# Finishing the last image's routing, table and scatter in step NB instead of step NB + 1, across all compute engines

A Trainium2 kernel in raw Bass, reviewed for correctness before it was run.

## The reference

~~~python
import numpy as np
import jax
import jax.numpy as jnp
def _softmax(x, axis=-1):
    return jax.nn.softmax(x, axis=axis)
def _gelu(x):
    return jax.nn.gelu(x, approximate=True)
def _silu(x):
    return jax.nn.silu(x)
def _sigmoid(x):
    return jax.nn.sigmoid(x)
def _layernorm(x, axis=-1, eps=1e-05):
    m = jnp.mean(x, axis=axis, keepdims=True)
    v = jnp.var(x, axis=axis, keepdims=True)
    return (x - m) / jnp.sqrt(v + eps)
def _scatter_add(tgt, idx, src, axis=0):
    return tgt.at[idx].add(src)
def _segment_sum(src, seg, n):
    return jax.ops.segment_sum(src, seg, n)
kernel_name = 'mk_vit_tower_postln_d1_tok_img256_r4_6442ec'
def setup_inputs(seed: int=0):
    np.random.seed(seed)
    _w = jnp.asarray
    def _rec_inputs():
        import jax
        import jax.numpy as jnp
        _rk = jax.random.key(seed)
        x = -0.000395706 + 0.999959 * jax.random.normal(jax.random.fold_in(_rk, 1), (32, 1, 224, 224), jnp.float32)
        return x
    x = _rec_inputs()
    def _L0_tok_setup():
        import jax, jax.numpy as jnp
        import numpy as np
        IMAGE_SIZE = 224
        PATCH_SIZE = 7
        EMBED_DIM = 64
        NUM_PATCHES = (IMAGE_SIZE // PATCH_SIZE) ** 2
        PATCH_DIM = PATCH_SIZE ** 2
        key = jax.random.key(seed)
        kx, kw, kb, kp = jax.random.split(key, 4)
        x = jax.random.normal(kx, (64, 1, IMAGE_SIZE, IMAGE_SIZE), dtype=jnp.float32)
        bound = 1.0 / np.sqrt(PATCH_DIM)
        W = jax.random.uniform(kw, (EMBED_DIM, PATCH_DIM), minval=-bound, maxval=bound, dtype=jnp.float32)
        b = jax.random.uniform(kb, (EMBED_DIM,), minval=-bound, maxval=bound, dtype=jnp.float32)
        pos = jax.random.uniform(kp, (1, NUM_PATCHES, EMBED_DIM), dtype=jnp.float32)
        return {'x': x, 'W': W, 'b': b, 'pos': pos}
    _L0_tok_all = _L0_tok_setup()
    _L0_tok_in = {k: v for k, v in _L0_tok_all.items() if k in ('W', 'b', 'pos')}
    del _L0_tok_all
    def _L0_attn_setup():
        import jax, jax.numpy as jnp
        import numpy as np
        import math
        B, S, D = (4, 1024, 64)
        key = jax.random.key(seed)
        ks = jax.random.split(key, 9)
        s = 1.0 / math.sqrt(D)
        return {'src': jax.random.normal(ks[0], (B, S, D), dtype=jnp.float32), 'Wq': jax.random.normal(ks[1], (D, D), dtype=jnp.float32) * s, 'bq': jax.random.normal(ks[2], (D,), dtype=jnp.float32) * s, 'Wk': jax.random.normal(ks[3], (D, D), dtype=jnp.float32) * s, 'bk': jax.random.normal(ks[4], (D,), dtype=jnp.float32) * s, 'Wv': jax.random.normal(ks[5], (D, D), dtype=jnp.float32) * s, 'bv': jax.random.normal(ks[6], (D,), dtype=jnp.float32) * s, 'Wo': jax.random.normal(ks[7], (D, D), dtype=jnp.float32) * s, 'bo': jax.random.normal(ks[8], (D,), dtype=jnp.float32) * s}
    _L0_attn_all = _L0_attn_setup()
    _L0_attn_in = {k: v for k, v in _L0_attn_all.items() if k in ('Wq', 'bq', 'Wk', 'bk', 'Wv', 'bv', 'Wo', 'bo')}
    del _L0_attn_all
    def _L0_ffn_setup():
        import math
        import jax, jax.numpy as jnp
        import numpy as np
        CAPACITY_FACTOR = 1.25
        key = jax.random.key(seed)
        ks = jax.random.split(key, 5)
        B, L, D, F, E = (8, 2048, 64, 256, 8)
        h = jax.random.normal(ks[0], (B, L, D), dtype=jnp.float32)
        gate_w = jax.random.normal(ks[1], (D, E), dtype=jnp.float32) * 0.02
        gate_b = jnp.zeros((E,), dtype=jnp.float32)
        w1 = jax.random.normal(ks[2], (E, D, F), dtype=jnp.float32) * (1.0 / math.sqrt(D))
        b1 = jnp.zeros((E, F), dtype=jnp.float32)
        w2 = jax.random.normal(ks[3], (E, F, D), dtype=jnp.float32) * (1.0 / math.sqrt(F))
        b2 = jnp.zeros((E, D), dtype=jnp.float32)
        return {'h': h, 'gate_w': gate_w, 'gate_b': gate_b, 'w1': w1, 'b1': b1, 'w2': w2, 'b2': b2}
    _L0_ffn_all = _L0_ffn_setup()
    _L0_ffn_in = {k: v for k, v in _L0_ffn_all.items() if k in ('gate_w', 'gate_b', 'w1', 'b1', 'w2', 'b2')}
    del _L0_ffn_all
    return {'x': x, 'L0_tok_W': _L0_tok_in['W'], 'L0_tok_b': _L0_tok_in['b'], 'L0_tok_pos': _L0_tok_in['pos'], 'L0_attn_Wq': _L0_attn_in['Wq'], 'L0_attn_bq': _L0_attn_in['bq'], 'L0_attn_Wk': _L0_attn_in['Wk'], 'L0_attn_bk': _L0_attn_in['bk'], 'L0_attn_Wv': _L0_attn_in['Wv'], 'L0_attn_bv': _L0_attn_in['bv'], 'L0_attn_Wo': _L0_attn_in['Wo'], 'L0_attn_bo': _L0_attn_in['bo'], 'L0_ffn_gate_w': _L0_ffn_in['gate_w'], 'L0_ffn_gate_b': _L0_ffn_in['gate_b'], 'L0_ffn_w1': _L0_ffn_in['w1'], 'L0_ffn_b1': _L0_ffn_in['b1'], 'L0_ffn_w2': _L0_ffn_in['w2'], 'L0_ffn_b2': _L0_ffn_in['b2']}
def reference(x, L0_tok_W, L0_tok_b, L0_tok_pos, L0_attn_Wq, L0_attn_bq, L0_attn_Wk, L0_attn_bk, L0_attn_Wv, L0_attn_bv, L0_attn_Wo, L0_attn_bo, L0_ffn_gate_w, L0_ffn_gate_b, L0_ffn_w1, L0_ffn_b1, L0_ffn_w2, L0_ffn_b2):
    import jax
    import jax.numpy as jnp
    def _L0_tok_ref(x, W, b, pos):
        import jax, jax.numpy as jnp
        import numpy as np
        IMAGE_SIZE = 224
        PATCH_SIZE = 7
        EMBED_DIM = 64
        NUM_PATCHES = (IMAGE_SIZE // PATCH_SIZE) ** 2
        PATCH_DIM = PATCH_SIZE ** 2
        B = x.shape[0]
        p = PATCH_SIZE
        n = IMAGE_SIZE // p
        patches = x.reshape(B, n, p, n, p).transpose(0, 1, 3, 2, 4).reshape(B, n * n, p * p)
        out = jnp.einsum('bnd,ed->bne', patches, W) + b + pos
        return out
    def _L0_attn_ref(src, Wq, bq, Wk, bk, Wv, bv, Wo, bo):
        import jax, jax.numpy as jnp
        import numpy as np
        import math
        B, S, D = (4, 1024, 64)
        q = src @ Wq.T + bq
        k = src @ Wk.T + bk
        v = src @ Wv.T + bv
        row_mask = (q[:, :, 0] != 0) & (k[:, :, 0] != 0)
        mask = row_mask[:, :, None]
        scale = 1.0 / math.sqrt(D)
        scores = jnp.einsum('bid,bjd->bij', q, k) * scale
        scores = jnp.where(mask, scores, jnp.float32(-1000000000.0))
        prob = jax.nn.softmax(scores, axis=-1)
        prob = jnp.where(mask, prob, 0.0)
        out = jnp.einsum('bij,bjd->bid', prob, v)
        return out @ Wo.T + bo
    def _L0_ffn_ref(h, gate_w, gate_b, w1, b1, w2, b2):
        import math
        import jax, jax.numpy as jnp
        import numpy as np
        CAPACITY_FACTOR = 1.25
        B, L, D = h.shape
        E = gate_w.shape[1]
        T = B * L
        C = max(1, math.ceil(CAPACITY_FACTOR * T / E))
        x = h.reshape(T, D)
        logits = x @ gate_w + gate_b
        probs = jax.nn.softmax(logits, axis=-1)
        idx = jnp.argmax(probs, axis=-1)
        prb = jnp.take_along_axis(probs, idx[:, None], axis=1)[:, 0]
        one_hot = jax.nn.one_hot(idx, E, dtype=jnp.float32)
        pos = (jnp.cumsum(one_hot, axis=0) * one_hot).sum(-1).astype(jnp.int32) - 1
        kept = pos < C
        pos_safe = jnp.where(kept, pos, C)
        buf = jnp.zeros((E, C, D), dtype=h.dtype).at[idx, pos_safe].set(x, mode='drop')
        hmid = jax.nn.relu(jnp.einsum('ecd,edf->ecf', buf, w1) + b1[:, None, :])
        ybuf = jnp.einsum('ecf,efd->ecd', hmid, w2) + b2[:, None, :]
        pos_g = jnp.minimum(pos, C - 1)
        y_tok = ybuf[idx, pos_g] * (prb * kept)[:, None]
        y = y_tok.reshape(B, L, D)
        y = jnp.nan_to_num(y, nan=0.0, posinf=10000.0, neginf=-10000.0)
        return y
    h = _L0_tok_ref(x, L0_tok_W, L0_tok_b, L0_tok_pos)
    h = _layernorm(h + _L0_attn_ref(h, L0_attn_Wq, L0_attn_bq, L0_attn_Wk, L0_attn_bk, L0_attn_Wv, L0_attn_bv, L0_attn_Wo, L0_attn_bo), axis=-1)
    h = _layernorm(h + _L0_ffn_ref(h, L0_ffn_gate_w, L0_ffn_gate_b, L0_ffn_w1, L0_ffn_b1, L0_ffn_w2, L0_ffn_b2), axis=-1)
    return h
_drawn_inputs = setup_inputs
def setup_inputs(seed=0):
    import zlib
    import numpy as np
    out = dict(_drawn_inputs(seed))
    spreads = {'L0_ffn_gate_b': (0.0, 0.1), 'L0_ffn_b1': (0.0, 0.8), 'L0_ffn_b2': (0.0, 0.8)}
    factors = {'L0_attn_bq': 4.446, 'L0_attn_bk': 8.0}
    for name, (base, spread) in spreads.items():
        noise = np.random.default_rng([zlib.crc32(name.encode()), seed]).standard_normal(out[name].shape)
        drawn = base * np.exp(spread * noise) if base else spread * noise
        out[name] = jnp.asarray(drawn.astype(out[name].dtype))
    for name, factor in factors.items():
        out[name] = (out[name] * factor).astype(out[name].dtype)
    return out
~~~

## The kernel before

This version passed the check below.

Parts that the change does not touch are left out, as marked.

~~~python
from contextlib import ExitStack
import numpy as np
import concourse.bass as bass
from concourse import mybir
F32 = mybir.dt.float32
F32R = mybir.dt.float32r
BF16 = mybir.dt.bfloat16
U32 = mybir.dt.uint32
ALU = mybir.AluOpType
ACT = mybir.ActivationFunctionType
AX = mybir.AxisListType
NB = 32
S = 1024
D = 64
PATCH = 49
P = 128
NT = S // P
T = NB * S
E = 8
FF = 256
CAP = -(-5 * T // (4 * E))
EPS = 1e-5
FAR = float(1 << 20)
FMAX = 3.4028235e38
ROW = D + 2
KTOK = D + 1 + PATCH
KA = D + 1
CG = D + E
GH = CG + 2
GP = D - 1 + GH
GT = CG + 1
HALF = 512
HB = FF // P
W1C = FF + 1
W2C = HB * D + HB
UNIT = 256
UT = UNIT // P
PAIRS = 2
CT = PAIRS * UT
REGION = T + UNIT
DUMMY = E * REGION
SLOTS = DUMMY + UNIT
BIG = float(1 << 19)
PACK = 1 << 19
NC = (NB * S // UNIT + E) // 4
HOST = [*range(6, NB + 1)]
INSIDE = len(HOST)
# ... lines 48 to 54 left out
IMAGE = [image_of(c) for c in range(NC)]
TABLES = sorted(set(IMAGE))
TAKEN = [4 * IMAGE.count(n) for n in TABLES]
STARTS = [sum(TAKEN[:i]) for i in range(len(TABLES))]
UNITS = sum(TAKEN)
LEFT = max(TAKEN)
LAST = IMAGE.index(NB - 1)
NBUF = 5
NOUT = 4
WIDE = (P, P, 1, E, E, NT, E, E * E, LEFT, E, E + 1)
DEEP = (KTOK, D, D, D, E, 1, KA)
def build(nc, x, posT, wqk, wide, deep, w, out):
    slots = nc.dram_tensor("slots", (SLOTS, ROW), F32, kind="Internal").ap()
    with ExitStack() as ctx:
        def sb(name, shape, dt=F32):
            return ctx.enter_context(nc.sbuf_tensor(name, shape, dt))
        def ps(name, shape):
            return ctx.enter_context(nc.psum_tensor(name, shape, F32))
        def sem(name):
            return ctx.enter_context(nc.semaphore(name))
# ... lines 75 to 215 left out
        def turned_back(c):
            return back_place(c).rearrange("p (j u d) -> p u j d", j=CT, d=D)
        w_loaded = sem("w_loaded")
        x_loaded = [sem(f"x_loaded{i}") for i in range(2)]
# ... lines 220 to 251 left out
        vs_ready = sem("vs_ready")
        rstd_ready = sem("rstd_ready")
        gap_ready = sem("gap_ready")
        ex_ready = sem("ex_ready")
# ... lines 256 to 283 left out
        pool_step = sem("pool_step")
        last_sd_ready = sem("last_sd_ready")
        last_rows_ready = sem("last_rows_ready")
        POOL_SET = 2
        GS = 13
        NW = 4
        def of_parity(n, p, per):
            return (per // 2) * n + per - (per // 2) * p
        def run_windows(step, rounds):
            for b in range(-2, NB + 2):
                step(b, b % 6, lambda k: (b + k) // 3, lambda k: 0 <= b + k < NB)
            rounds()
        def chunk_of(b):
            return HOST.index(b) if b in HOST else None
        def max_place(n, j):
            return p_st if isinstance(n, int) and n == 0 and j % 2 else p_sm
        def projected(n, r):
            return p_u if n == 0 and r == 0 else p_misc
        def after(eng, s, value):
            if not isinstance(value, int) or value > 0:
# ... lines 304 to 310 left out
        PS = 2
        block = ctx.enter_context(nc.Block())
        @block.sync
        def _(sp):
# ... lines 315 to 328 left out
            def load_chunk(c):
                r = c % NBUF
                sp.wait_ge(table_ready, TABLES.index(IMAGE[c]) + 1)
                at, e = [], []
                for u in range(2 * PAIRS):
# ... lines 334 to 350 left out
            def step(b, c, third, has):
# ... lines 352 to 365 left out
                if has(4):
                    sp.wait_ge(xl_ready, b + 4)
                    sp.wait_ge(w_loaded, 16 * NW)
                    sp.dma_start(xr[KA:KTOK, :], x[b + 4, :, :]).then_inc(raw_loaded, 16)
                if chunk_of(b + 1) is not None:
                    load_chunk(chunk_of(b + 1))
                if has(3) and has(0):
                    load_patches(b + 3, 1 - par)
# ... lines 374 to 384 left out
            for r in range(NOUT):
                missing = 16 * UT if r == (NC - 1) % NOUT else 0
                sp.wait_ge(b_scattered[r], 16 * NT * len(range(r, NC, NOUT)) - missing)
        @block.tensor
        def _(pe):
# ... lines 390 to 404 left out
            def qk_product(n, p):
# ... lines 406 to 408 left out
                after(pe, v_ready, 2 * n - 2)
                if chunk_of(n - 3) is not None:
                    pe.wait_ge(b_yT_ready, chunk_of(n - 3) + 1)
                for w, part in ((w_qkh, xh), (w_qkh, xl), (w_qkl, xh)):
                    for a in range(2):
# ... lines 414 to 416 left out
            def project(n, p, r, qk_next):
                if r == 0:
# ... lines 419 to 421 left out
                    after(pe, t_ready, n - 1)
                    if chunk_of(n - 1) is not None:
                        pe.wait_ge(b_xT_ready, chunk_of(n - 1) + 1)
                    if chunk_of(n - 2) is not None:
                        pe.wait_ge(b_p_ready, chunk_of(n - 2) + 1)
                elif n == 0:
                    pe.wait_ge(lo_ready, 2)
                else:
                    pe.wait_ge(v_ready, 2 * n + 1)
                    if chunk_of(n - 1) is not None:
                        pe.wait_ge(b_relu, 2 * PAIRS * HB * (chunk_of(n - 1) + 1))
                for j in range(4):
                    t = 4 * r + j
# ... lines 435 to 437 left out
            def max_scores(n, t, nth, j):
                if j == 0:
                    pe.wait_ge(spread_qk[t], 64 * nth + 64)
                    after(pe, shift_ready, n)
                    after(pe, pos_read, n - 2)
                after(pe, max_done, j - 1 if isinstance(n, int) and n == 0 else NT * n + j)
                for a, keys in ((0, sK[t]), (1, hi[n % 2])):
                    h = slice(a * D, (a + 1) * D)
# ... lines 446 to 476 left out
            def turn_sums(n, qk_next):
                pe.wait_ge(u_ready, n + 1)
                if qk_next:
                    pe.wait_ge(lo_ready, n + 4)
                else:
                    after(pe, v_ready, 2 * min(n + 2, NB))
                    if chunk_of(n) is not None:
                        pe.wait_ge(b_yT_ready, chunk_of(n) + 1)
                for j in range(NT):
                    last = pe.matmul(p_misc[:, j // 4, (j % 4) * GT:(j % 4 + 1) * GT],
                                     uu[:, j * P:(j + 1) * P], w_j[:, :], start=True, stop=True)
                last.then_inc(turn_done, 1)
            def rows_turn(c):
# ... lines 490 to 494 left out
                elif c == INSIDE:
                    pe.wait_ge(exp_done, NT * NB)
                else:
                    pe.wait_ge(b_xT_ready, c)
                for j in range(CT):
# ... lines 500 to 529 left out
            def down(c):
# ... lines 531 to 537 left out
                    pe.wait_ge(b_yT_ready, c)
                for v in range(PAIRS):
                    for f in range(HB):
                        for u in range(2):
                            last = pe.matmul(place[u * D:(u + 1) * D, v * UNIT:(v + 1) * UNIT],
                                             b_w[:, r, v, u, W1C + f * D:W1C + (f + 1) * D], b_h[:, f, u, v, :],
                                             start=(f == 0), stop=(f == HB - 1))
                last.then_inc(b_y_done, 1)
            def positions(n):
                pe.wait_ge(oh_ready, n + 1)
                after(pe, tail_g, GS * n)
                pe.wait_ge(max_done, NT * min(n + 3, NB) if isinstance(n, int) else NT * n + 3 * NT)
                if n in TABLES:
                    pe.matmul(p_cnt, ones16[:, :], acc[:, :], start=True, stop=False)
                    pe.matmul(p_cnt, ones16[:, :], ohs[:, :], start=False, stop=True)
                pe.matmul(p_pos, ones16[:, :], per_column(acc[:, :], E), start=True, stop=False)
                for j in range(NT):
                    pe.matmul(p_pos[:, j:NT, :], id16[:, :],
                              oh[:, j, :].unsqueeze(1).broadcast_to([P, NT - j, E]),
                              start=False, stop=False, skip_group_check=j > 0)
                pe.matmul(p_pos, strict16[:, :], per_column(ohs[:, :], E), start=False, stop=True)\
                    .then_inc(pos_done, 1)
            def step(b, c, third, has):
                par = c % 2
                q = 1 - par
                if has(0):
                    max_turn(b, par)
                if has(-2):
                    positions(b - 2)
                if b == -1:
                    project(0, q, 0, True)
                if has(2):
                    qk_product(b + 2, par)
                for k in range(NT):
                    if has(0):
                        scores(b, par, c % 3, k)
                    if has(-1):
                        if k == 0:
                            weighted_sum(b - 1, q, 3)
                        if k == 1:
                            turn_sums(b - 1, has(2))
                    if k == 2 and has(0):
                        weighted_sum(b, par, 0, (0,))
                    m, back = chunk_of(b), chunk_of(b - 1)
                    if m is not None and k == 2:
                        rows_turn(m)
                    if back is not None and b <= NB and k == 2:
                        pe.wait_ge(t_ready, min(b, NB))
                        turn_back(back)
                    if m is not None and k in (4, 5):
                        up(m, k - 4)
                    if m is not None and k == 7:
                        down(m)
                    if has(1):
                        max_scores(b + 1, (c + 1) % 3, third(1), k)
                        if k == 6 or k == 3 and b >= 0:
                            project(b + 1, q, k // 6, has(2))
                    if has(0):
                        if k == 2:
                            weighted_sum(b, par, 0, (1,))
                        if k in (4, 5):
                            weighted_sum(b, par, 1, (k - 4,))
                        if k == 7:
                            weighted_sum(b, par, 2)
            def rounds():
                rows_turn(INSIDE)
                for c in range(INSIDE, NC):
                    up(c, 0)
                    if c == INSIDE:
                        pe.wait_ge(exp_done, NT * NB)
                    turn_back(c - 1)
                    up(c, 1)
                    if c + 1 < NC:
                        rows_turn(c + 1)
                    down(c)
                turn_back(NC - 1)
            run_windows(step, rounds)
        @block.scalar
        def _(act):
# ... lines 617 to 648 left out
            def u_copy(n):
                act.wait_ge(pv_done, 4 * n + 4)
                after(act, turn_done, n)
                act.activation(uu[:, :], flat(p_u), ACT.Copy).then_inc(u_ready, 1)
            def square(n):
                act.wait_ge(uc_ready, n + 1)
                after(act, vs_ready, n)
                act.activation(sq[:, :, :], uc[:, :, 0:D], ACT.Square).then_inc(sq_ready, 1)
            def last_deviation():
                act.wait_ge(vs_ready, NB)
                act.activation(sd[:, :], vs[:, :], ACT.Sqrt, bias=b_eps[:, 0:1], scale=1.0 / D)\
                    .then_inc(last_sd_ready, 1)
            def gate_exp(n):
                act.wait_ge(gap_ready, n + 1)
# ... lines 663 to 698 left out
                act.wait_ge(b_c_ready, c + 1)
                if c >= 1:
                    act.wait_ge(b_vs_ready, c)
                act.activation(b_sq[:, :, :], b_c[:, :, :], ACT.Square).then_inc(b_sq_ready, 1)
            def deviation(c):
                act.wait_ge(b_vs_ready, c + 1)
                if c >= 1:
                    act.wait_ge(b_rs_ready, c)
                act.activation(b_sd[:, :], b_vs[:, :], ACT.Sqrt, bias=b_eps[:, 0:1], scale=1.0 / D)\
                    .then_inc(b_sd_ready, 1)
            def step(b, c, third, has):
                par = c % 2
                q = 1 - par
                m, back, done = chunk_of(b), chunk_of(b - 1), chunk_of(b - 2)
                if has(2):
                    qk_high(b + 2, par, c % 3, third(0))
                if m is not None:
                    rows_beside(m)
                for k in range(NT):
                    if k == 1 and has(-1):
                        u_copy(b - 1)
                    if k == 1 and has(3):
                        split_high(b + 3)
                    if done is not None and b <= NB and k == 2:
                        deviation(done)
                    if has(0):
                        exponent(b, k)
                    if m is not None and k == 2:
                        xT_copy(m)
                    if k == 5 and b == NB:
                        last_deviation()
                    if m is not None and k in (4, 5):
                        rectify(m, k - 4)
                    if k == 3 and has(-1):
                        square(b - 1)
                    if k == 7 and has(-1):
                        gate_exp(b - 1)
                    if k in (3, 6) and has(1):
                        v_copy(b + 1, q, k // 6)
                if m is not None:
                    sums_copy(m)
                if back is not None and b <= NB:
                    squares(back)
            def rounds():
                rows_beside(INSIDE)
                xT_copy(INSIDE)
                for c in range(INSIDE, NC):
                    deviation(c - 2)
                    rectify(c, 0)
                    if c + 1 < NC:
                        rows_beside(c + 1)
                    rectify(c, 1)
                    if c + 1 < NC:
                        xT_copy(c + 1)
                    sums_copy(c)
                    squares(c - 1)
                deviation(NC - 2)
                squares(NC - 1)
                deviation(NC - 1)
            run_windows(step, rounds)
        @block.vector
        def _(dve):
            links = [1]
# ... lines 762 to 835 left out
            TS = 3
            def attend(n, p):
                def step(i, ins):
                    ins.then_inc(tail_v, 1)
# ... lines 840 to 842 left out
                after(dve, uc_ready, n)
                dve.reciprocal(rs[:, :].rearrange("p (a t) -> p a t", a=2), turned[:, :, :, GT - 1])
                step(1, dve.tensor_scalar(kz[:, :], hh[:, p, :, GH - 1], 0.0, None, ALU.not_equal))
                step(2, dve.scalar_tensor_tensor(out=mk[:, :], in0=hh[:, p, :, GH - 2], scalar=0.0,
                                                 in1=kz[:, :], op0=ALU.not_equal, op1=ALU.mult))
                step(3, dve.tensor_tensor(rm[:, :], rs[:, :], mk[:, :], ALU.mult))
                dve.tensor_tensor(four(tt[:, :, :]), turned[:, :, :, 0:CG],
                                  four(per_token(rm[:, :], CG)), ALU.mult).then_inc(t_ready, 1)
            def last_residual():
                dve.wait_ge(t_ready, NB)
                dve.wait_ge(pool_step, PS * (NB - 1))
                dve.wait_ge(sq_ready, NB - 1)
                dve.tensor_tensor(uc[:, :, :], tt[:, :, :], hh[:, (NB - 1) % 2, :, 0:CG], ALU.add)\
                    .then_inc(uc_ready, 1)
            def last_rows():
                p = (NB - 1) % 2
                dve.wait_ge(scattered[p], of_parity(NB - 3, p, 16 * NT))
                dve.tensor_tensor(rows[:, p, :, 0:D], uc[:, :, 0:D], per_token(rstd[:, :], D), ALU.mult)
                dve.tensor_scalar(rows[:, p, :, D + 1], rows[:, p, :, D + 1], float(2 * S), None, ALU.add)\
                    .then_inc(last_rows_ready, 1)
            def sum_squares(n):
                dve.wait_ge(sq_ready, n + 1)
                after(dve, rstd_ready, n)
                dve.tensor_reduce(vs[:, :], sq[:, :, :], AX.X, ALU.add).then_inc(vs_ready, 1)
            def gate_step(n, i, ins):
                ins.then_inc(tail_g, 1)
                dve.wait_ge(tail_g, GS * n + i)
            def gate_logits(n):
                dve.wait_ge(rstd_ready, n + 1)
                gate_step(n, 1, dve.tensor_tensor(lg[:, :, :], uc[:, :, D:CG],
                                                  per_token(rstd[:, :], E), ALU.mult))
                gate_step(n, 2, dve.tensor_tensor(lb[:, :, :], lg[:, :, :],
                                                  per_column(c_gb[:, :], E), ALU.add))
                gate_step(n, 3, dve.tensor_reduce(lm[:, :], lb[:, :, :], AX.X, ALU.max))
            def gate_gaps(n):
                after(dve, ex_ready, n)
                dve.tensor_tensor(ld[:, :, :], lb[:, :, :], per_token(lm[:, :], E), ALU.subtract)\
# ... lines 880 to 884 left out
                gate_step(n, 5, dve.tensor_reduce(pm[:, :], pri[:, :, :], AX.X, ALU.max))
            def gate_choice(n):
                gate_step(n, 6, dve.tensor_tensor(oh[:, :, :], pri[:, :, :], per_token(pm[:, :], E),
                                                  ALU.is_equal))
                with nc.allow_low_precision("counts up to 8"):
                    dve.tensor_reduce(ohs[:, :], oh[:, :, :].rearrange("p j e -> p e j"), AX.X, ALU.add)\
                        .then_inc(oh_ready, 1)
            def probability(n, p):
                dve.wait_ge(ex_ready, n + 1)
                gate_step(n, 7, dve.tensor_reduce(se[:, :], ex[:, :, :], AX.X, ALU.add))
                dve.reciprocal(pr[:, :], se[:, :])
            steps = [0]
            def table(ins):
# ... lines 898 to 900 left out
            def count_rows():
                table(dve.tensor_tensor(t_cnt[:, :], p_cnt, c_base[:, :], ALU.add))
            def full_units(n):
                last = n == TABLES[-1]
                if last:
                    table(dve.tensor_scalar(t_up[:, :], t_cnt[:, :], float(UNIT - 1), None, ALU.add))
                ends = t_up if last else t_cnt
                table(dve.tensor_scalar(t_f[:, :], ends[:, :], -UNIT, None, ALU.bitwise_and))
                table(dve.tensor_tensor(t_av[:, :], t_f[:, :], c_next[:, 0:E], ALU.subtract))
# ... lines 910 to 913 left out
                table(dve.tensor_reduce(t_c[:, 1:E + 1], t_cum[:, :, :], AX.X, ALU.add))
            def past_experts(n):
                k = TAKEN[TABLES.index(n)]
                table(dve.tensor_tensor(t_ge[:, 0:k, :], c_unit[:, 0:k].unsqueeze(2).broadcast_to([P, k, E]),
                                        per_column_e(t_c[:, 1:E + 1], k), ALU.is_ge))
                begin, end = (t_s, t_cnt) if n == TABLES[-1] else (c_next, t_f)
                table(dve.tensor_tensor(t_da[:, :], begin[:, 1:E + 1], end[:, :], ALU.subtract))
            def name_units(n):
                i = TABLES.index(n)
                k, at = TAKEN[i], STARTS[i]
                table(dve.scalar_tensor_tensor(out=t_rd[:, 0:k, :], in0=per_column_e(t_da[:, :], k), scalar=float(PACK),
# ... lines 925 to 928 left out
            def name_last(n):
                i = TABLES.index(n)
                k, at = TAKEN[i], STARTS[i]
                table(dve.tensor_reduce(t_e[:, 0:k], t_ge[:, 0:k, :], AX.X, ALU.add))
# ... lines 933 to 938 left out
                dve.scalar_tensor_tensor(out=tab[:, at:at + k], in0=t_ex[:, 0:k], scalar=float(PACK),
                                         in1=t_rc[:, 0:k], op0=ALU.mult, op1=ALU.add).then_inc(table_ready, 1)
            def take_units(n):
                rows_taken = float(UNIT * TAKEN[TABLES.index(n)])
                table(dve.tensor_scalar(t_m[:, :], t_c[:, :], rows_taken, None, ALU.min))
                table(dve.tensor_tensor(t_x[:, :], t_m[:, 1:E + 1], t_m[:, 0:E], ALU.subtract))
                table(dve.tensor_tensor(c_next[:, 0:E], c_next[:, 0:E], t_x[:, :], ALU.add))
            def slot_index(n, p):
                dve.wait_ge(pos_done, n + 1)
                if n in TABLES:
                    count_rows()
                gate_step(n, 8, dve.scalar_tensor_tensor(out=kp[:, :, :], in0=p_pos, scalar=float(CAP),
# ... lines 951 to 956 left out
                gate_step(n, 11, dve.tensor_reduce(kept[:, :], kp[:, :, :], AX.X, ALU.add))
                after(dve, scattered[p], of_parity(n - 2, p, 16 * NT) if n >= 2 else 0)
                dve.tensor_tensor(rows[:, p, :, D], kept[:, :], pr[:, :], ALU.mult).then_inc(prob_ready, 1)
                gate_step(n, 12, dve.tensor_copy(idx[:, p, :], si[:, :]))
                with nc.allow_low_precision("counts up to 256"):
                    gate_step(n, 13, dve.tensor_tensor(acc[:, :], acc[:, :], ohs[:, :], ALU.add))
            def weigh(c):
                r = c % NBUF
                dve.wait_ge(b_back_done, c + 1)
                if c >= 1:
                    dve.wait_ge(b_num_ready, c)
                dve.tensor_tensor(b_p[:, :, :].rearrange("p (u j) d -> p u j d", u=2), turned_back(c),
                                  b_in[:, r, :, :, D].unsqueeze(3).broadcast_to([P, 2, CT, D]), ALU.mult)\
                    .then_inc(b_p_ready, 1)
            def finite(c):
                dve.wait_ge(b_p_ready, c + 1)
                dve.tensor_scalar(b_fin[:, :, :], b_p[:, :, :], 0.0, 0.0, ALU.mult, ALU.is_equal)
                dve.tensor_scalar(b_pos[:, :, :], b_p[:, :, :], 0.0, 1e4, ALU.max, ALU.min)
            def to_numbers(c):
                if c >= 1:
                    dve.wait_ge(b_u_ready, c)
# ... lines 978 to 982 left out
                dve.copy_predicated(b_n[:, :, :], b_fin[:, :, :], b_p[:, :, :]).then_inc(b_num_ready, 1)
            def residual_sum(c):
                r, o = c % NBUF, c % NOUT
                dve.wait_ge(b_num_ready, c + 1)
                if c >= NOUT:
                    dve.wait_ge(b_scattered[o], 16 * NT * (c // NOUT))
                dve.tensor_copy(b_ix[:, o, :].rearrange("p (u j) -> p u j", u=2), b_in[:, r, :, :, D + 1])
                dve.tensor_tensor(b_u[:, :, :].rearrange("p (u j) d -> p u j d", u=2),
                                  b_n[:, :, :].rearrange("p (u j) d -> p u j d", u=2), b_in[:, r, :, :, 0:D], ALU.add)\
                    .then_inc(b_u_ready, 1)
                dve.wait_ge(b_u_ready, c + 1)
                dve.tensor_reduce(b_mu[:, :], b_u[:, :, :], AX.X, ALU.add).then_inc(b_mu_ready, 1)
            def centre(c):
                dve.wait_ge(b_mu_ready, c + 1)
                dve.tensor_scalar(b_mm[:, :], b_mu[:, :], 1.0 / D, None, ALU.mult).then_inc(b_mm_ready, 1)
                dve.wait_ge(b_mm_ready, c + 1)
                if c >= 1:
                    dve.wait_ge(b_o_ready, c)
                dve.tensor_tensor(b_c[:, :, :], b_u[:, :, :], per_token(b_mm[:, :], D), ALU.subtract)\
                    .then_inc(b_c_ready, 1)
            def sum_of_squares(c):
                dve.wait_ge(b_sq_ready, c + 1)
                if c >= 1:
                    dve.wait_ge(b_sd_ready, c)
                dve.tensor_reduce(b_vs[:, :], b_sq[:, :, :], AX.X, ALU.add).then_inc(b_vs_ready, 1)
            def scaled(c):
                dve.wait_ge(b_sd_ready, c + 1)
                dve.reciprocal(b_rs[:, :], b_sd[:, :]).then_inc(b_rs_ready, 1)
                dve.wait_ge(b_rs_ready, c + 1)
                dve.tensor_tensor(b_o[:, c % NOUT, :, :], b_c[:, :, :], per_token(b_rs[:, :], D), ALU.mult)\
                    .then_inc(b_o_ready, 1)
            def step(b, c, third, has):
                par = c % 2
                q = 1 - par
                m, back, done = [chunk_of(b - i) if b <= NB else None for i in range(3)]
                inside = m is not None or back is not None
                if has(0):
                    shift(b, par)
                if has(-2):
                    probability(b - 2, par)
                    slot_index(b - 2, par)
                if has(2):
                    qk_low(b + 2, par, c % 3, third(0))
                for j in range(NT):
                    if j == 1 and inside and has(-1):
                        attend(b - 1, q)
                    if back is not None and j == 2:
                        weigh(back)
                    if has(1):
                        row_max(b + 1, q, j)
                    if j == 1 and not inside and has(-1):
                        attend(b - 1, q)
                    if j == 1 and b == NB:
                        last_residual()
                    if b - 2 in TABLES[:-1]:
                        if j == 1:
                            full_units(b - 2)
                        if j == 2:
                            past_experts(b - 2)
                        if j == 3:
                            name_units(b - 2)
                        if j == 4:
                            take_units(b - 2)
                    if j == (0 if has(0) else 3) and has(3):
                        split_low(b + 3)
                    if has(-1):
                        if j == 3:
                            sum_squares(b - 1)
                        if j == 5 and b == NB:
                            dve.wait_ge(last_sd_ready, 1)
                            dve.reciprocal(rstd[:, :], sd[:, :]).then_inc(rstd_ready, 1)
                        if j == 5:
                            gate_logits(b - 1)
                        if j == 6:
                            gate_gaps(b - 1)
                        if j == 7:
                            gate_choice(b - 1)
                        if j == 7 and b == NB:
                            last_rows()
                    if done is not None:
                        if j == 0:
                            sum_of_squares(done)
                        if j == 2:
                            scaled(done)
                    if back is not None:
                        if j == 3:
                            finite(back)
                        if j == 4:
                            to_numbers(back)
                        if j == 5:
                            residual_sum(back)
                        if j == 6:
                            centre(back)
                if b - 2 == TABLES[-1]:
                    full_units(b - 2)
                    past_experts(b - 2)
                    name_last(b - 2)
            def rounds():
                for c in range(INSIDE - 1, NC):
                    sum_of_squares(c - 1)
                    weigh(c)
                    finite(c)
                    scaled(c - 1)
                    to_numbers(c)
                    residual_sum(c)
                    centre(c)
                sum_of_squares(NC - 1)
                scaled(NC - 1)
            run_windows(step, rounds)
        @block.gpsimd
        def _(pool):
            pool.memset(free[:, :, :], 0.0).then_inc(pool_set, 1)
            pool.wait_ge(pool_set, 1)
            pool.memset(free[:, :, D + 1:ROW], FAR).then_inc(pool_set, 1)
            pool.wait_ge(w_loaded, 16 * NW)
            pool.wait_ge(const_set, 2)
            for p in range(2):
                pool.tensor_scalar(rows[:, p, :, D + 1], c_tok[:, :], float((p - 2) * S), None, ALU.add)\
                    .then_inc(pool_set, 1)
            pool.wait_ge(pool_set, 4)
            def residual(n, p):
                wait_apart(pool, t_ready, n + 1)
                wait_apart(pool, v_ready, 2 * n + 2)
                wait_apart(pool, oh_ready, n)
# ... lines 1107 to 1112 left out
            def norm_root(n):
                wait_apart(pool, vs_ready, n + 1)
                counted(n, 1, pool.tensor_scalar(ve[:, :], vs[:, :], 1.0 / D, EPS, ALU.mult, ALU.add))
                pool.tensor_tensor(rstd[:, :], ve[:, :], c_half[:, :], ALU.pow).then_inc(rstd_ready, 1)
            def norm_rows(n, p):
                pool.wait_ge(rstd_ready, n + 1)
                if n >= 2:
                    pool.wait_ge(scattered[p], of_parity(n - 2, p, 16 * NT))
                pool.tensor_tensor(rows[:, p, :, 0:D], uc[:, :, 0:D], per_token(rstd[:, :], D), ALU.mult)
                counted(n, 2, pool.tensor_scalar(rows[:, p, :, D + 1], rows[:, p, :, D + 1], float(2 * S), None,
                                                 ALU.add))
            def scatter(n, p, tiles):
                if 0 in tiles:
                    wait_apart(pool, prob_ready, n + 1)
                    wait_apart(pool, tail_g, GS * n + GS)
                    if n == NB - 1:
                        pool.wait_ge(last_rows_ready, 1)
                    else:
                        wait_apart(pool, pool_step, PS * n + 2)
                for j in tiles:
                    pool.indirect_dma_start(slots, bass.IndirectOffsetOnAxis(ap=idx[:, p, j:j + 1], axis=0),
                                            rows[:, p, j, :], None, bounds_check=SLOTS - 1,
                                            oob_is_err=False).then_inc(scattered[p], 16)
            def spread_out(c, tiles=range(NT)):
                o = c % NOUT
                pool.wait_ge(b_o_ready, c + 1)
                if c == LAST and 0 in tiles:
                    for i in range(NOUT):
                        pool.wait_ge(b_scattered[i], 16 * NT * len(range(i, LAST, NOUT)))
                for j in tiles:
                    pool.indirect_dma_start(out_rows, bass.IndirectOffsetOnAxis(ap=b_ix[:, o, j:j + 1], axis=0),
                                            b_o[:, o, j, :], None, bounds_check=T - 1,
                                            oob_is_err=False).then_inc(b_scattered[o], 16)
            def step(b, c, third, has):
                par = c % 2
                full = has(0)
                done = chunk_of(b - 2) if b <= NB else None
                if done is not None:
                    if b == NB:
                        scatter(b - 2, par, range(NT))
                        spread_out(done)
                        return
                    scatter(b - 2, par, range(4))
                    residual(b - 1, 1 - par)
                    scatter(b - 2, par, range(4, NT))
                    norm_root(b - 1)
                    spread_out(done, range(5))
                    norm_rows(b - 1, 1 - par)
                    spread_out(done, range(5, NT))
                    return
                if has(-2):
                    scatter(b - 2, par, range(6 if full else 4))
                if has(-1):
                    residual(b - 1, 1 - par)
                if has(-2):
                    scatter(b - 2, par, range(6, NT) if full else range(4, 6))
                if has(-1):
                    norm_root(b - 1)
                    norm_rows(b - 1, 1 - par)
                if has(-2) and not full:
                    scatter(b - 2, par, range(6, NT))
            def rounds():
                for c in range(INSIDE - 2, NC - 1):
                    spread_out(c)
                spread_out(NC - 1, range(NT - UT))
            run_windows(step, rounds)
_INS = ["x", "posT", "wqk", "wide", "deep", "w"]
def kernel(x, L0_tok_W, L0_tok_b, L0_tok_pos, L0_attn_Wq, L0_attn_bq, L0_attn_Wk, L0_attn_bk, L0_attn_Wv,
# ... lines 1181 to 1186 left out
    def columns(a):
        return a.reshape(*a.shape[:-1], P, NT).swapaxes(-1, -2).reshape(a.shape)
    patches = np.asarray(x).reshape(NB, n, 7, n, 7).transpose(0, 2, 4, 1, 3).reshape(NB, PATCH, S)
    wq, wk = np.asarray(L0_attn_Wq), np.asarray(L0_attn_Wk)
# ... lines 1191 to 1193 left out
    def all_rows(a):
        a = np.asarray(a, f).reshape(-1)
        return np.broadcast_to(a, (P, a.size))
    first = REGION * np.arange(E) + UNIT
    sumcol = np.zeros((P, 1), f)
# ... lines 1199 to 1221 left out
    for name in _INS:
        a = np.ascontiguousarray(arrays[name])
        given[f"in_{name}"] = a
        args.append(nc.dram_tensor(f"in_{name}", a.shape, mybir.dt.from_np(a.dtype), kind="ExternalInput").ap())
    out = nc.dram_tensor("out_0", (NB, S, D), F32, kind="ExternalOutput").ap()
    build(nc, *args, out)
    r = run_bass_kernel_spmd(nc, [given], core_ids=[0])
    return r.results[0]["out_0"]
~~~

## The change

The last image's gate, slot positions, row scatter and final unit table used to run partly in step NB and partly in step NB + 1. This version brings all of it into step NB. The vector engine gets a dedicated `last_step` that runs the attention and norm chain first and postpones chunk work. Scalar, tensor and GpSimd work is reordered to match, so the final table and scatter are ready sooner for the remaining chunks.

~~~diff
--- before.py
+++ after.py
@@ -561,9 +561,9 @@
                 par = c % 2
                 q = 1 - par
                 if has(0):
                     max_turn(b, par)
-                if has(-2):
+                if has(-2) and b <= NB:
                     positions(b - 2)
                 if b == -1:
                     project(0, q, 0, True)
                 if has(2):
@@ -585,8 +585,10 @@
                         pe.wait_ge(t_ready, min(b, NB))
                         turn_back(back)
                     if m is not None and k in (4, 5):
                         up(m, k - 4)
+                    if k == 5 and b == NB:
+                        positions(NB - 1)
                     if m is not None and k == 7:
                         down(m)
                     if has(1):
                         max_scores(b + 1, (c + 1) % 3, third(1), k)
@@ -722,17 +724,18 @@
                     if done is not None and b <= NB and k == 2:
                         deviation(done)
                     if has(0):
                         exponent(b, k)
+                    if k == 2 and b == NB:
+                        square(NB - 1)
+                        last_deviation()
                     if m is not None and k == 2:
                         xT_copy(m)
-                    if k == 5 and b == NB:
-                        last_deviation()
                     if m is not None and k in (4, 5):
                         rectify(m, k - 4)
-                    if k == 3 and has(-1):
+                    if k == 3 and has(-1) and b < NB:
                         square(b - 1)
-                    if k == 7 and has(-1):
+                    if k == (4 if b == NB else 7) and has(-1):
                         gate_exp(b - 1)
                     if k in (3, 6) and has(1):
                         v_copy(b + 1, q, k // 6)
                 if m is not None:
@@ -1010,18 +1013,51 @@
                 dve.reciprocal(b_rs[:, :], b_sd[:, :]).then_inc(b_rs_ready, 1)
                 dve.wait_ge(b_rs_ready, c + 1)
                 dve.tensor_tensor(b_o[:, c % NOUT, :, :], b_c[:, :, :], per_token(b_rs[:, :], D), ALU.mult)\
                     .then_inc(b_o_ready, 1)
+            def last_step(par, back, done):
+                n = NB - 1
+                q = 1 - par
+                sum_of_squares(done)
+                attend(n, q)
+                last_residual()
+                full_units(n - 1)
+                sum_squares(n)
+                scaled(done)
+                past_experts(n - 1)
+                dve.wait_ge(last_sd_ready, 1)
+                dve.reciprocal(rstd[:, :], sd[:, :]).then_inc(rstd_ready, 1)
+                gate_logits(n)
+                gate_gaps(n)
+                gate_choice(n)
+                last_rows()
+                weigh(back)
+                name_units(n - 1)
+                take_units(n - 1)
+                probability(n, q)
+                slot_index(n, q)
+                full_units(n)
+                past_experts(n)
+                name_last(n)
+                finite(back)
+                to_numbers(back)
+                residual_sum(back)
+                centre(back)
             def step(b, c, third, has):
                 par = c % 2
                 q = 1 - par
                 m, back, done = [chunk_of(b - i) if b <= NB else None for i in range(3)]
                 inside = m is not None or back is not None
                 if has(0):
                     shift(b, par)
+                if b > NB:
+                    return
                 if has(-2):
                     probability(b - 2, par)
                     slot_index(b - 2, par)
+                if b == NB:
+                    last_step(par, back, done)
+                    return
                 if has(2):
                     qk_low(b + 2, par, c % 3, third(0))
                 for j in range(NT):
                     if j == 1 and inside and has(-1):
@@ -1031,10 +1067,8 @@
                     if has(1):
                         row_max(b + 1, q, j)
                     if j == 1 and not inside and has(-1):
                         attend(b - 1, q)
-                    if j == 1 and b == NB:
-                        last_residual()
                     if b - 2 in TABLES[:-1]:
                         if j == 1:
                             full_units(b - 2)
                         if j == 2:
@@ -1047,19 +1081,14 @@
                         split_low(b + 3)
                     if has(-1):
                         if j == 3:
                             sum_squares(b - 1)
-                        if j == 5 and b == NB:
-                            dve.wait_ge(last_sd_ready, 1)
-                            dve.reciprocal(rstd[:, :], sd[:, :]).then_inc(rstd_ready, 1)
                         if j == 5:
                             gate_logits(b - 1)
                         if j == 6:
                             gate_gaps(b - 1)
                         if j == 7:
                             gate_choice(b - 1)
-                        if j == 7 and b == NB:
-                            last_rows()
                     if done is not None:
                         if j == 0:
                             sum_of_squares(done)
                         if j == 2:
@@ -1072,12 +1101,8 @@
                         if j == 5:
                             residual_sum(back)
                         if j == 6:
                             centre(back)
-                if b - 2 == TABLES[-1]:
-                    full_units(b - 2)
-                    past_experts(b - 2)
-                    name_last(b - 2)
             def rounds():
                 for c in range(INSIDE - 1, NC):
                     sum_of_squares(c - 1)
                     weigh(c)
@@ -1144,14 +1169,18 @@
                                             b_o[:, o, j, :], None, bounds_check=T - 1,
                                             oob_is_err=False).then_inc(b_scattered[o], 16)
             def step(b, c, third, has):
                 par = c % 2
+                if b > NB:
+                    return
                 full = has(0)
-                done = chunk_of(b - 2) if b <= NB else None
+                done = chunk_of(b - 2)
                 if done is not None:
                     if b == NB:
                         scatter(b - 2, par, range(NT))
-                        spread_out(done)
+                        spread_out(done, range(2))
+                        scatter(b - 1, 1 - par, range(NT))
+                        spread_out(done, range(2, NT))
                         return
                     scatter(b - 2, par, range(4))
                     residual(b - 1, 1 - par)
                     scatter(b - 2, par, range(4, NT))
~~~

## The check

The check is the build for the chip, then a run in the instruction-level simulator with its race detector on. The run must end, and the outputs must be finite and agree with the reference within bounds. The ways it can end:

A. it passes
B. a data race: two accesses to the same memory (SBUF, PSUM or DRAM) that nothing orders, a PSUM bank conflict among them
C. a semaphore race: a wait that different increments can meet, or an increment or clear that is not ordered with a wait and can change what the wait sees
D. deadlock or hang: instructions wait on each other for ever, whether the build finds the cycle, the simulator stops, or the run times out
E. NaN or inf turns up in an output or on the way
F. wrong values: finite, but they differ from the reference by more than the check allows
G. a read of memory that was never written or still holds another tile's data, or an access out of bounds
H. the build refuses the kernel: no space, an operand or instruction that the hardware rules do not allow, or a check of the builder such as low-precision accumulation
I. the chip stops the program with an error

## The review, before the run

With NB = 32, INSIDE = 27 and HOST = 6..32, step 32 has m = 26, back = 25, done = 24. Step 33 now does nothing on PE, DVE or Pool. Old step 33 handled only image 31: positions, probability, slot index, last table and scatter. Each now appears exactly once in step 32.

**Deadlock, traced through step 32.**
- PE runs `positions(30)`, `weighted_sum(31)`, `turn_sums(31)`. ACT `u_copy(31)` at k=1 feeds `turn_sums`, and DVE `attend(31)` follows.
- ACT k=2: `deviation(24)` needs `b_vs_ready` 25, which `sum_of_squares(24)` gives first in `last_step`. `square(31)` needs `uc_ready` 32 from `last_residual`. `last_deviation` needs `vs_ready` 32 from `sum_squares(31)`, with only DVE-local `full_units(30)` before it.
- `xT_copy(26)`, `up(26,0)` and `rectify(26,0)` follow, then `gate_exp(31)` at k=4. Its `gap_ready` 32 comes from `gate_gaps(31)`, which needs only `last_sd_ready` and earlier work.
- DVE `weigh(25)` needs PE `turn_back(25)` at k=2, which needs `t_ready` 32 from `attend(31)`.
- `probability(31)` needs `gate_exp`. `slot_index(31)` needs `positions(31)`, which PE reaches after `up(26,1)`. No visible wait closes a cycle, even if `up` waits for `b_p_ready` 26, because `weigh(25)` precedes both.
- Pool `scatter(31)` waits for DVE. DVE's Pool waits include `scattered[1]` ≥ 64·29+64 = 1920 (scatter of image 29, step 31) and `b_scattered[1]` ≥ 768 (chunks 1..21). Both are earlier work.

**Counts.** `tail_g` stays monotone: image 30 ends at 403, and image 31 runs steps 1..13 to 416. `positions(31)` waits for 403 and `scatter(31)` for 416. `oh_ready`, `pos_done`, `ex_ready`, `prob_ready` and `rstd_ready` all end at 32. Parity is right: `q` = 1 on DVE and `1 - par` = 1 on Pool, for image 31.

**Table buffers.** `full_units`, `past_experts`, `name_units` and `take_units` for image 30 all precede `count_rows` for 31, so `t_cnt` and `c_next` are not overwritten early. The calls are now unconditional, so 30 must be in TABLES. A chunk needs at least four more full units, and 4(n+1)−7 ≥ 4(c+1) gives n ≥ c+2. Chunk 28 on image 30 fits that, but `image_of` is not shown.

**p_pos and p_cnt.** `positions(31)` follows `slot_index(30)` through `tail_g` 403, and `max_done` 256 covers the scores. The waits in `max_scores` and `positions` point to sharing with `p_sm`. Mid-run `max_scores` already interleaves with `up`, `turn_back` and `weigh` without waiting for their readers, so those places should not share that bank.

**Least trusted place.** `weigh(25)` now comes after `gate_choice(31)`. Formerly `oh_ready` 32 inside `positions(31)` also proved `weigh(25)` finished; now it does not. PE work to check against `weigh(25)` is `down(26)` and `rows_turn(27)`.
- `down(25)` against `weigh(24)` in step 31 had no order from `project` either (none there), and that version passed.
- `rows_turn(27)` waits for `exp_done` 256, which suggests a move to the score banks. `turn_back(25)` waits for `t_ready`, which suggests `p_misc`.
- `up(27,0)` needs `xT_copy(27)`, which ACT issues after `squares(25)`, hence after `centre(25)` and `weigh(25)`.

The Trainium skill's PSUM page makes any two engines on one bank and quadrant at once a collision, so a shared bank here would be fatal if nothing orders the two. The visible waits argue against it.

**SBUF reuse.** `ex` is safe because `gap_ready` 32 follows `probability(30)`. `sq` is protected by `vs_ready` 31, and `rows[:,1]` and `idx[:,1]` by `scattered[1]` 1920. `rstd` and `uc` are protected by `pool_step` 62. `acc` is updated only after `pos_done` 32. `b_p`, `b_c` and `b_sq` keep explicit waits. `b_ix` and `b_o` are read after `b_o_ready`.

**DRAM.** `scatter(31)` was already unordered with `scatter(30)` and with loads of earlier full units, on disjoint rows. Splitting `spread_out(24)` into 2 + 6 keeps its total increment at 128.

**Numerics.** The operations are the same and in the same per-image order.

Chances: A 0.83, B 0.06, C 0.01, D 0.05, E 0.01, F 0.02, G 0.01, H 0.01, I 0.00.

Forecast: A.

## The result

The version passed the check. It also gave the right result on a Trainium2 chip.

## An earlier try

An earlier version of this change deadlocked:

~~~text
DeadlockException: Deadlock detected!
simulate(): machine quiescent with 34 timeline(s) still parked — deadlock:
  core 0 I-10462: parked on SemWait { wait: SyncWait { sync_type: semaphore, id: 141, ant_name: Some("gap_ready"), wait_mode: sem_ge_imm, wait_value: Some(11), wait_reg: None }, receive_overhead_ns: 4 }
  core 0 I-13496: parked on SemWait { wait: SyncWait { sync_type: semaphore, id: 173, ant_name: Some("b_scattered0"), wait_mode: sem_ge_imm, wait_value: Some(128), wait_reg: None }, receive_overhead_ns: 7 }
  core 0 I-13497: parked on DeviceAcquire { device: Engine { engine: DVE, component: WAIT_STAGE }, role: OTHER, parts: DeviceParts { mask: 65535, mode: 0 } }
  core 0 I-13499: parked on DeviceAcquire { device: Engine { engine: DVE, component: WAIT_STAGE }, role: OTHER, parts: DeviceParts { mask: 65535, mode: 0 } }
  core 0 I-13501: parked on DeviceAcquire { device: Engine { engine: DVE, component: WAIT_STAGE }, role: OTHER, parts: DeviceParts { mask: 65535, mode: 0 } }
  core 0 I-13503: parked on DeviceAcquire { device: Engine { engine: DVE, component: WAIT_STAGE }, role: OTHER, parts: DeviceParts { mask: 65535, mode: 0 } }
[cut]
~~~

From that version to this one:

~~~diff
--- before.py
+++ after.py
@@ -1164,29 +1164,29 @@
                 if c == LAST and 0 in tiles:
                     for i in range(NOUT):
                         pool.wait_ge(b_scattered[i], 16 * NT * len(range(i, LAST, NOUT)))
                 for j in tiles:
                     pool.indirect_dma_start(out_rows, bass.IndirectOffsetOnAxis(ap=b_ix[:, o, j:j + 1], axis=0),
                                             b_o[:, o, j, :], None, bounds_check=T - 1,
                                             oob_is_err=False).then_inc(b_scattered[o], 16)
             def step(b, c, third, has):
                 par = c % 2
+                if b > NB:
+                    return
                 full = has(0)
-                done = chunk_of(b - 2) if b <= NB else None
+                done = chunk_of(b - 2)
                 if done is not None:
                     if b == NB:
                         scatter(b - 2, par, range(NT))
                         spread_out(done, range(2))
                         scatter(b - 1, 1 - par, range(NT))
                         spread_out(done, range(2, NT))
                         return
-                if b > NB:
-                    return
                     scatter(b - 2, par, range(4))
                     residual(b - 1, 1 - par)
                     scatter(b - 2, par, range(4, NT))
                     norm_root(b - 1)
                     spread_out(done, range(5))
                     norm_rows(b - 1, 1 - par)
                     spread_out(done, range(5, NT))
                     return
                 if has(-2):
~~~

## Which parts matter

Each of these was run through the same check:

- the change without its part at lines 565 to 589 (from `if has(-2):`) of the kernel before: passed the check
- the change without its part at lines 1035 to 1053 (from `if j == 1 and b == NB:`) of the kernel before: passed the check

## Why

**GpSimd `step`, where the earlier try failed.** There, `if b > NB: return` stood after the `if b == NB:` branch. The rest of the `done` body, from `scatter(b - 2, par, range(4))` to the last `spread_out`, became dead code behind that return.

Steps 8 to 31 have chunks 0 to 23 as `done`. In that try they fell through to the generic path, which scatters but never calls `spread_out`. The code gives the chain as follows.
- In the vector step, `residual_sum(back)` at `j == 5` comes before `gate_gaps(b - 1)` at `j == 6`.
- In step 11, `back` is chunk 4, whose wait is 16 · 8 · (4 // 4) = 128 on `b_scattered[0]`. Only `spread_out(0)`, due in GpSimd step 8, could supply that.
- VectorE therefore never reached `gate_gaps(10)`. `gate_exp(10)` on ScalarE then waited for `gap_ready` 11.

The printed part of the message names these two waits: `b_scattered0` at 128 and `gap_ready` at 11. This was a missing signal, not a cycle. The passing version moves the guard to the top of `step`, and the body is live again.

**Vector against scalar in step 32.** On ScalarE at `k == 2`, `deviation(24)` comes before `square(NB - 1)` and `last_deviation()`. In `last_step`, `sum_of_squares(done)` comes before `dve.wait_ge(last_sd_ready, 1)`, so `b_vs_ready` 25 arrives first. With `sum_of_squares(done)` moved below that wait, ScalarE would hold at `deviation(24)`, which stands ahead of `square(NB - 1)`, and VectorE already at `sq_ready` 32 in `sum_squares(n)`: a cycle (not run).

**Vector against tensor.** PE waits `t_ready` 32 before `turn_back(25)`. `attend(n, q)` stands before `weigh(back)`, which needs `b_back_done` 26. The reverse order would close a cycle (not run).

**Position counts.** `positions(31)` runs once, because `if has(-2) and b <= NB:` removes the old call. It waits for `tail_g` 13 · 31 = 403, so `slot_index(30)` has finished with `p_pos`. The run with the PE part left out put the call back at the start of step 33 and passed. Its place at `k == 5` is therefore not needed for the result. Keeping both calls would let a second one rewrite `p_pos` with no shown wait to hold it for `slot_index(31)` (not run).

**Unit table.** `full_units(n - 1)` through `take_units(n - 1)` precede `slot_index(n, q)`, whose `count_rows` overwrites `t_cnt`. `full_units(n)` and `name_last(n)` follow it.

**Old branches in the vector loop.** The run that kept the `b == NB` branches for `last_residual` and the reciprocal passed. They are unreachable there, because `last_step(par, back, done)` is followed by `return`. That run says nothing about the order inside `last_step`.

**Not settled.**
- No run isolates the order in `last_step`, the scalar moves, or the 2 + 6 split of `spread_out`.
- `finite(back)` and `to_numbers(back)` are now adjacent. The shown lines carry no semaphore on `b_pos`, and lines 978 to 982 are left out. The Trainium skill's VectorE page reports stale same-engine reads after writes, which a semaphore or one intervening Vector instruction removed in its measurements. The pass shows only that nothing was reported.
- The PSUM placement of `up`, `down` and `turn_back`, and `image_of`, are left out too. Their safety rests on the pass.
- No timing is shown, so whether the change gains time is open.

## On a chip

This version gave the right result on a Trainium2 chip, so what stays open is whether it does so under other engine timings, and no repeated runs are shown. Two places stand out: `finite(back)` next to `to_numbers(back)`, by the Trainium skill's VectorE page on same-engine reads after writes, and any PSUM bank shared by two engines, by its PSUM page. The deciding lines for both are left out.

## The review in hindsight

The forecast was right. The deciding step was tracing step 32 engine by engine and finding the named waits of ScalarE and PE on VectorE supplied early enough in `last_step`: `sum_of_squares(24)` before `last_deviation` is needed, `attend(31)` before `weigh(25)`, and `gate_gaps(31)` before `gate_exp(31)`.

Two points went unargued. The review said of `b_scattered[1]` ≥ 768 and `scattered[1]` that "Both are earlier work." That is right, but the review does not show that the edited GpSimd `step` still performs that work in steps 8 to 31. In this version it does; the earlier try lost the `spread_out` half of it. Reading the new guard against the indentation of the `done` body would have closed the point.

The review also did not mention that `last_step` makes `finite(back)` and `to_numbers(back)` adjacent. Before, `take_units(30)` stood between them in step 32, and in `rounds` `scaled(c - 1)` still does.

Its least trusted place, PSUM reuse around `weigh(25)`, held up. The argument there was openly inference, and the pass agrees with it without proving the reason.

## What to carry to other kernels

When an early return is added for a last trip, check which statements it now covers on every other trip. In the earlier try a misplaced return silently dropped the `spread_out` calls of 24 steps, and the hang surfaced on another engine. When work of a last trip is pulled forward, list each engine's calls in code order and check that no call that supplies a wait stands behind a wait that itself depends on later work of the waiting engine, directly or through other engines. Also look for same-engine producer and consumer calls that the reordering has made adjacent, since program order alone does not make such a read safe.
